# A change to a kernel

A Trainium2 kernel in raw Bass. Each change is traced through the code before it is run; then its result is given, and at the end why.

## The inputs

From the reference program:

~~~python
kernel_name = 'mk_perceiver_d1_seqx_r4_1a2707'
~~~

The reference program's inputs, by name, type and shape:

~~~text
x: float32 [4, 256, 256]
ctx_768: float32 [4, 4096, 192]
L0_xattn_wq: float32 [256, 256]
L0_xattn_bq: float32 [256]
L0_xattn_wk: float32 [256, 192]
L0_xattn_bk: float32 [256]
L0_xattn_wv: float32 [256, 192]
L0_xattn_bv: float32 [256]
L0_xattn_wo: float32 [256, 256]
L0_xattn_bo: float32 [256]
L0_attn_w_qkv: float32 [256, 768]
L0_attn_b_qkv: float32 [768]
L0_attn_w_out: float32 [256, 256]
L0_attn_b_out: float32 [256]
L0_ffn_Wr: float32 [256, 16]
L0_ffn_br: float32 [16]
L0_ffn_W1: float32 [16, 256, 1024]
L0_ffn_b1: float32 [16, 1024]
L0_ffn_W2: float32 [16, 1024, 256]
L0_ffn_b2: float32 [16, 256]
~~~

## The kernel

This version passes the check below. Parts that the changes do not touch are left out, as marked.

~~~python
from contextlib import ExitStack
import numpy as np
import concourse.bass as bass
from concourse import mybir
F32 = mybir.dt.float32
BF16 = mybir.dt.bfloat16
F32R = mybir.dt.float32r
U32 = mybir.dt.uint32
I32 = mybir.dt.int32
ACT = mybir.ActivationFunctionType
ALU = mybir.AluOpType
AX_X = mybir.AxisListType.X
P = 128
BATCH, SEQ, EMB = 4, 256, 256
KV, CTX = 4096, 192
HEADS, HD = 16, 16
TOK = BATCH * SEQ
TT = TOK // P
BT = SEQ // P
KE = EMB // P
# ... lines 21 to 30 left out
K_AT, Q_AT = (0, HD, NEG + NP), (0, HD, NEG + NP)
# ... lines 32 to 34 left out
ROOT_BITS = float(0x5F3759DF)
INVERSE_BITS = float(0x7EF311C7)
# ... lines 37 to 40 left out
H = P // 2
FULL, SPLIT = 17, 7
TILES = FULL + SPLIT
LAST = GROUPS - 1
# ... lines 45 to 52 stand in the diff
def split(j):
    return ORDER[j] >= FULL
def split_no(j):
    return sum(split(i) for i in range(j))
# ... lines 57 to 84 left out
LEAD_PIECES, FIRST_AT = lead_pieces()
FIRST_AT.update((2 * j - 23, [("v", 0, j)]) for j in range(12, KT // 2))
ONES_AT = {-33: 0, -27: 2, -21: 4}
S_BANKS = (0, 2)
# ... lines 89 to 95 stand in the diff
X_BANK, O_BANK = 6, 7
TOK_BANKS = (X_BANK, 0)
class Tally:
    def __init__(self, sem):
        self.sem, self.n = sem, 0
    def up(self):
        self.n += 1
        return self.sem
# ... lines 104 to 122 left out
    b, at = divmod(n + KT, NG * KT)
# ... lines 124 to 126 left out
    g, at = divmod(n + KT, KT)
    if at == KT - 3 and 0 <= g < GROUPS:
        jobs.append(("neg", g))
    g, at = divmod(n - KT, KT)
# ... lines 131 to 147 left out
        after = {job[0] for job in side_jobs(n + 1)} if n + 1 < STEPS else set()
# ... lines 149 to 174 left out
        self.nc, self.at = nc, at
    def tile(self, name, shape, dt=F32):
        n = int(np.prod(shape))
        size = (n * (2 if dt == BF16 else 4) + 31) // 32 * 32
        v = self.nc.alloc_sbuf_tensor_at(name, [P, n], dt, offset=self.at)[:, :]
        self.at += size
        assert self.at <= self.nc.sbuf_usable_end, (name, self.at)
        if len(shape) == 2:
            v = v.rearrange("p (a b) -> p a b", a=shape[0])
        elif len(shape) == 3:
            v = v.rearrange("p (a b c) -> p a b c", a=shape[0], b=shape[1])
        return v
def build(nc, a, out, scratch):
    ctx = ExitStack()
    with ctx:
        def semaphore(name):
            return ctx.enter_context(nc.semaphore(name))
        def semaphores(*names):
            return [semaphore(n) for n in names]
        psum = ctx.enter_context(nc.psum_tensor("psum", [P, 8 * CH], F32))
        def bank(i, n=1):
            return psum[:, i * CH:(i + n) * CH]
        sp_all = Space(nc, (nc.sbuf_base + 31) // 32 * 32)
        x = sp_all.tile("x", (TT, EMB))
        identf = sp_all.tile("identf", (P,))
# ... lines 200 to 254 left out
        xn3 = s3.tile("xn3", (TT, EMB))
# ... lines 256 to 262 left out
        row_no = s3.tile("row_no", (P,))
# ... lines 264 to 268 left out
        before = s3.tile("before", (P,), BF16)
# ... lines 270 to 283 left out
        both = s3.tile("both", (TT, BANKS), BF16)
# ... lines 285 to 316 left out
        s4 = Space(nc, routed)
# ... lines 318 to 342 left out
        placesf = s4.tile("placesf", (2, 2 * TT))
        in_tile = s4.tile("in_tile", (2 * TT, TILES))
        at_tile = s4.tile("at_tile", (2 * TT, TILES + 2 * LATE), F32R)
        gate_hi = s4.tile("gate_hi", (TT, 2), F32R)
        gate_lo = s4.tile("gate_lo", (TT, 2), F32R)
        late_parts = s4.tile("late_parts", (2 * LATE,))
        late_gate = s4.tile("late_gate", (LATE,))
        late_at = s4.tile("late_at", (LATE, TT))
        at_row = s4.tile("at_row", (2 * TT, P), F32R)
        spare = s4.tile("spare", (TILES,))
        second = s4.tile("second", (TILES,))
        from_row = s4.tile("from_row", (TILES,), U32)
        to_row = s4.tile("to_row", (TILES,), U32)
        w1s = [s4.tile(f"w1s{i}", (KE, HID)) for i in range(RING)]
        w2s = [s4.tile(f"w2s{i}", (HC, EMB)) for i in range(RING)]
        b1s = [s4.tile(f"b1s{i}", (HC,)) for i in range(RING)]
        xin = [s4.tile(f"xin{i}", (EMB,)) for i in range(XRING)]
        xTt = [s4.tile(f"xTt{i}", (KE, P)) for i in range(2)]
        hid = [s4.tile(f"hid{i}", (HC, P)) for i in range(2)]
# ... lines 362 to 367 stand in the diff
        ld_ctx = [semaphore(f"ld_ctx{c}") for c in range(NCH // 2)]
        ld_k = [semaphore(f"ld_k{i}") for i in range(FIRST_QUADS - 1)]
        ld_duo = [semaphore(f"ld_duo{i}") for i in range(2)]
        st_qk, pool_lo = semaphores("st_qk", "pool_lo")
# ... lines 372 to 397 left out
        pe_count, pe_rank, dve_owns, pe_owner, dve_owner, dve_atrow, pe_pair, dve_from, dve_to, pool_gate = semaphores(
            "pe_count", "pe_rank", "dve_owns", "pe_owner", "dve_owner", "dve_atrow", "pe_pair", "dve_from", "dve_to", "pool_gate")
        ld_w12 = [semaphore(f"ld_w12{i}") for i in range(RING)]
        ld_x = [semaphore(f"ld_x{i}") for i in range(XRING)]
        pe_x, dve_xT, pe_up, act_h, dve_h, pe_y, dve_y = semaphores(
            "pe_x", "dve_xT", "pe_up", "act_h", "dve_h", "pe_y", "dve_y")
        pe_third, dve_third, dve_root3, pool_rows3 = semaphores(
            "pe_third", "dve_third", "dve_root3", "pool_rows3")
        dve_attile, pool_attile = semaphores("dve_attile", "pool_attile")
        act_raw, dve_raw, pe_hid, pool_ends0 = semaphores("act_raw", "dve_raw", "pe_hid", "pool_ends0")
        st_y = [semaphore(f"st_y{i}") for i in range(YRING)]
        pe_gT, act_gT, pe_b2, dve_b2, dve_out, st_o = semaphores(
            "pe_gT", "act_gT", "pe_b2", "dve_b2", "dve_out", "st_o")
        ld_y = [semaphore(f"ld_y{b}") for b in range(BATCH)]
        st_zero, dve_late, dve_chosen, pe_late = semaphores("st_zero", "dve_late", "dve_chosen", "pe_late")
        pe_lategate = semaphore("pe_lategate")
# ... lines 414 to 429 left out
        def load_q(e, g):
# ... lines 431 to 436 left out
            for s in range(3):
                for i in range(2):
                    at = hg % 2 * 64 + i * 32
                    dst = queries[g % 3][64 * i + Q_AT[s]:64 * i + Q_AT[s] + HD].bitcast(F32)
# ... lines 441 to 444 left out
                    e.dma_start(dst, src).then_inc(ld_q[g % 3], 16)
        block = ctx.enter_context(nc.Block())
        @block.tensor
        def _(e):
# ... lines 449 to 775 left out
            def early(j):
                dst = bank(M_BANKS[j % 2])
# ... lines 778 to 841 left out
            def keep_busy(n, to):
                for _ in range(n):
                    e.matmul(bank(to)[:, 0:P], identb, identb, start=True, stop=True)
# ... lines 845 to 857 left out
            for i in range(1, PAIRS):
# ... lines 859 to 868 left out
                elif i == QK_AT:
                    for m in range(2 * KE):
                        qk_half(1, m, bank(m)).then_inc(pe_half, 1)
                elif i == V_AT:
# ... lines 873 to 889 left out
            keep_busy(6, L3_BANKS[1])
# ... lines 891 to 897 left out
            keep_busy(26, T3_BANKS[1])
            turn3(3)
            turn3(2)
            keep_busy(6, T3_BANKS[0])
# ... lines 902 to 911 left out
            keep_busy(28, 5)
# ... lines 913 to 918 left out
            keep_busy(40, 5)
            e.wait_ge(pool_gate, 1)
            e.matmul(bank(6)[:, 0:P], gate.rearrange("p t e -> p (t e)"), identf, start=True, stop=True).then_inc(pe_gT, 1)
            e.wait_ge(dve_owns, 1)
# ... lines 923 to 950 stand in the diff
                for n in loads:
                    e.wait_ge(ld_w12[n % RING], 48 * (n // RING + 1))
# ... lines 953 to 960 stand in the diff
                        e.wait_ge((act_h, dve_h)[hb], j - 1)
                    dst = bank(2 * (j % 2) + hb)
                    if split(j):
                        for k in range(KE):
                            for half in range(2):
                                rows = slice(half * H, half * H + H)
                                i = e.matmul(dst[rows], xTt[j % 2][:, k, rows], w1s[w[half]][:, k, hb * CH:(hb + 1) * CH],
                                             start=(k == 0), stop=(k == KE - 1))
                    else:
                        for q in range(HC // 2):
                            hc = hb * (HC // 2) + q
                            for k in range(KE):
                                i = e.matmul(dst[:, q * P:(q + 1) * P], w1s[w[0]][:, k, hc * P:(hc + 1) * P], xTt[j % 2][:, k],
                                             start=(k == 0), stop=(k == KE - 1))
                    i.then_inc(pe_up, 1)
            def turn_hidden(j):
                for hb in range(2):
                    e.wait_ge((act_raw, dve_raw)[hb], split_no(j) + 1)
                    for q in range(HC // 2):
                        at = (hb * (HC // 2) + q) * P
                        i = e.transpose(bank(2 * (j % 2) + hb)[:, q * P:(q + 1) * P], hid_raw[:, at:at + P], identf)
                    i.then_inc(pe_hid, 1)
            def down(j):
# ... lines 984 to 987 left out
                dst = bank(4 + j % 2)[:, 0:EMB]
                for hc in range(HC):
                    if hc == HC // 2:
                        e.wait_ge(dve_h, j + 1)
                    if split(j):
                        for half in range(2):
                            rows = slice(half * H, half * H + H)
                            i = e.matmul(dst[rows], hid[j % 2][:, hc, rows], w2s[w[half]][:, hc],
                                         start=(hc == 0), stop=(hc == HC - 1))
                    else:
                        i = e.matmul(dst, hid[j % 2][:, hc], w2s[w[0]][:, hc], start=(hc == 0), stop=(hc == HC - 1))
# ... lines 999 to 1008 stand in the diff
                    turn_hidden(s - 1)
            def to_tokens(i, late):
                t = e.matmul(bank(i // 2)[:, i % 2 * EMB:(i % 2 + 1) * EMB], at_row[:, late * TT + i].bitcast(F32),
                             yout[(TILES - LATE + late) % YRING], start=(late == 0), stop=(late == LATE - 1))
                if i % 2 and late == LATE - 1:
                    t.then_inc(pe_late, 1)
            e.wait_ge(dve_chosen, 4 * LATE)
            e.wait_ge(dve_y, TILES - 1)
            to_tokens(0, 0)
            to_tokens(2, 0)
            e.wait_ge(dve_y, TILES)
            for i in range(TT):
                for late in range(LATE):
# ... lines 1022 to 1024 left out
        def _(e):
# ... lines 1026 to 1029 left out
            def key_ones(place):
                for hh in range(2):
                    e.activation(keys[:, hh, place:place + 2],
                                 identf[:, 0:1].rearrange("p (a b) -> p a b", a=1).broadcast_to([P, 2, CH]),
# ... lines 1034 to 1039 left out
            def empty(job):
# ... lines 1041 to 1049 left out
                elif kind == "k":
# ... lines 1051 to 1056 left out
                elif kind == "kk":
# ... lines 1058 to 1062 left out
                elif kind == "v":
# ... lines 1064 to 1086 left out
            def ocopy(g):
# ... lines 1088 to 1090 left out
                e.activation(o_raw, bank(O_BANK)[:, 0:SEQ], ACT.Copy).then_inc(act_ocopy, 1)
            def ocopy2(p):
# ... lines 1093 to 1095 left out
                e.activation(o_raw2[2 if p == PAIRS - 1 else p % 2], bank(O_BANK)[:, 0:SEQ], ACT.Copy).then_inc(act_ocopy2, 1)
# ... lines 1097 to 1134 left out
            def neg_rows(p):
# ... lines 1136 to 1138 left out
                e.activation(neg_rows2[p % 2], bank(X_BANK)[:, 0:SEQ], ACT.Copy).then_inc(x_free, 1)
            def half(n):
# ... lines 1141 to 1148 left out
                else:
                    t = n - 3 * KE
                    i = e.activation(vals2_of[:, TT // 2 + t, :, 0:HD],
                                     bank(t)[:, 0:EMB].rearrange("p (h w) -> p h w", w=HD), ACT.Copy)
# ... lines 1153 to 1162 left out
            def row3():
                i = upper[0]
                e.wait_ge(dve_root3, 2)
                e.activation(xn3[:, i], x[:, i], ACT.Identity, scale=rstd[:, i:i + 1], bias=sq[:, i:i + 1]).then_inc(act_rows, 1)
            upper = range(TT // 2, TT)
            def turned3(b, n):
                e.wait_ge(pe_t3, n)
                e.activation(xT3[b].rearrange("p k t -> p (k t)"), bank(T3_BANKS[b]), ACT.Copy).then_inc(act_t3, 1)
# ... lines 1171 to 1174 left out
            def close_rest():
# ... lines 1176 to 1180 left out
                e.dma_start(total2[p // 2 % 2][rows],
                            raw[HD::32].rearrange("p (o t) -> p o t", o=1).broadcast_to([GH, HD, SEQ])).then_inc(land, 16)
# ... lines 1183 to 1201 left out
            turned3(1, 2)
            row3()
            turned3(3, 3)
            turned3(2, 4)
# ... lines 1206 to 1211 stand in the diff
                if split(j):
                    n = split_no(j)
                    if n:
                        e.wait_ge(pe_hid, 2 * n)
                    e.activation(hid_raw[:, 0:CH], src, ACT.Copy).then_inc(act_raw, 1)
# ... lines 1217 to 1225 left out
            by_pair = scratch["rows_y"][0:2 * TOK].rearrange("(c p i) e -> p c i e", c=2, i=TT)
            for i in range(YRING):
                e.wait_ge(st_y[i], y_stored(i, TILES - LATE))
            for b in range(BATCH):
                e.dma_start(picked[:, TT + b * BT:TT + (b + 1) * BT], by_pair[:, 1, b * BT:(b + 1) * BT]).then_inc(
                    ld_y[b], 16)
        @block.vector
        def _(e):
            own = Tally(dve_seq)
            def statistics(tiles):
# ... lines 1236 to 1243 left out
                e.tensor_scalar(half_var[:, sl], mv[:, sl, 1], EPS, -0.5, ALU.add, ALU.mult).then_inc(own.up(), 1)
            def root_first(tiles):
# ... lines 1246 to 1248 left out
                e.tensor_scalar(r.bitcast(I32), v.bitcast(I32), -0.5, ROOT_BITS, ALU.mult, ALU.add).then_inc(own.up(), 1)
                e.wait_ge(dve_seq, own.n)
                e.tensor_tensor(c, r, r, ALU.mult).then_inc(own.up(), 1)
                e.wait_ge(dve_seq, own.n)
                e.scalar_tensor_tensor(c, c, 2.0 * CUBE, h, ALU.mult, ALU.mult).then_inc(own.up(), 1)
                e.wait_ge(dve_seq, own.n)
                e.scalar_tensor_tensor(c, c, 1.25 / CUBE, c, ALU.add, ALU.mult).then_inc(own.up(), 1)
            def root_rest(tiles, last=None):
# ... lines 1257 to 1259 left out
                e.scalar_tensor_tensor(r, c, 1.875, r, ALU.add, ALU.mult).then_inc(own.up(), 1)
                e.wait_ge(dve_seq, own.n)
                e.tensor_tensor(c, r, r, ALU.mult).then_inc(own.up(), 1)
                e.wait_ge(dve_seq, own.n)
                e.tensor_tensor(c, c, h, ALU.mult).then_inc(own.up(), 1)
                e.wait_ge(dve_seq, own.n)
                e.scalar_tensor_tensor(r, c, 1.5, r, ALU.add, ALU.mult).then_inc(last if last else own.up(), 1)
# ... lines 1267 to 1269 left out
            def apply(xn, tiles, done):
                e.wait_ge(dve_seq, own.n)
                for i in tiles:
                    e.tensor_scalar(xn[:, i], x[:, i], mv[:, i, 0:1], rstd[:, i:i + 1],
                                    ALU.subtract, ALU.mult).then_inc(done, 1)
# ... lines 1275 to 1315 left out
            def guess(u):
# ... lines 1317 to 1320 left out
                e.tensor_scalar(inverse.bitcast(I32), total.bitcast(I32), -1.0, INVERSE_BITS, ALU.mult, ALU.add).then_inc(dve_guess, 1)
# ... lines 1322 to 1357 left out
            def add_third(qt):
# ... lines 1359 to 1361 left out
                e.tensor_tensor(x[:, i], bank(W_BANKS[qt])[:, 0:EMB], x[:, i], ALU.add).then_inc(dve_third, 1)
            def add_out2(b):
# ... lines 1364 to 1366 left out
                e.tensor_tensor(rows, bank(X_BANK).rearrange("p (t c) -> p t c", t=BT), rows, ALU.add).then_inc(x_free, 1)
            def add_last():
# ... lines 1369 to 1371 left out
                e.tensor_tensor(rows, bank(X_BANK).rearrange("p (t c) -> p t c", t=BT), rows, ALU.add).then_inc(x_free, 1)
                e.wait_ge(x_free, X_NO["out"] + 1)
            def add_last2():
                for qt in range(BT):
# ... lines 1376 to 1378 left out
                    e.tensor_tensor(x[:, i], bank(L3_BANKS[qt])[:, 0:EMB], x[:, i], ALU.add).then_inc(dve_lastx, 1)
# ... lines 1380 to 1415 left out
            e.scalar_tensor_tensor(sq[:, BT:], mv[:, BT:, 0], -1.0, rstd[:, BT:], ALU.mult, ALU.mult).then_inc(dve_root1, 1)
# ... lines 1417 to 1451 left out
            def logits(part):
# ... lines 1453 to 1455 left out
                e.tensor_tensor(logit[:, part * TT // 2:(part + 1) * TT // 2],
                                bank((X_BANK, O_BANK)[part])[:, 0:TT // 2 * BANKS].rearrange("p (t e) -> p t e", t=TT // 2),
                                over_tiles(br, TT // 2), ALU.add).then_inc(own.up(), 1)
            def choose(part):
# ... lines 1460 to 1470 left out
                for c in range(2):
                    e.tensor_tensor(hot[c][:, sl], over_tiles(bank_no, nt), over_banks(idxf[:, sl, c], nt),
                                    ALU.is_equal).then_inc(own.up(), 1)
                e.wait_ge(dve_seq, own.n)
                e.tensor_tensor(both[:, sl], hot[0][:, sl], hot[1][:, sl], ALU.add).then_inc(dve_both, 1)
# ... lines 1476 to 1519 left out
            e.scalar_tensor_tensor(sq[:, shifted], mv[:, shifted, 0], -1.0, rstd[:, shifted], ALU.mult, ALU.mult).then_inc(dve_root3, 1)
# ... lines 1521 to 1525 left out
            e.tensor_tensor(less, logit, top8[:, :, 0:1].broadcast_to([P, TT, BANKS]), ALU.subtract).then_inc(dve_sub, 1)
            e.tensor_tensor(less2, top8[:, :, 0:2], top8[:, :, 0:1].broadcast_to([P, TT, 2]), ALU.subtract).then_inc(dve_sub, 1)
            e.wait_ge(pe_count, 1)
            counts = bank(4)[:, 0:BANKS]
            e.tensor_tensor(filled, counts.rearrange("p (k e) -> p k e", k=1).broadcast_to([P, 2, BANKS]),
                            round_up.rearrange("p (k e) -> p k e", e=1).broadcast_to([P, 2, BANKS]),
                            ALU.add).then_inc(own.up(), 1)
# ... lines 1533 to 1539 left out
            for n, d in enumerate((1, 2, 4, 8)):
                dst = ends[n % 2]
                e.wait_ge(dve_seq, own.n)
                e.tensor_tensor(dst[:, :, BANKS:], src[:, :, BANKS:], src[:, :, BANKS - d:2 * BANKS - d],
                                ALU.add).then_inc(own.up(), 1)
                src = dst
# ... lines 1546 to 1548 left out
                elif n == 2:
                    e.reciprocal(prec, psumr).then_inc(own.up(), 1)
                elif n == 3:
                    e.tensor_tensor(gates, prob2, prec.rearrange("p (t o) -> p t o", o=1).broadcast_to([P, TT, 2]),
                                    ALU.mult).then_inc(dve_gates, 1)
            last_tile = src[:, :, BANKS:]
            e.tensor_tensor(halves, own_tiles[:, 1], own_tiles[:, 0], ALU.subtract).then_inc(own.up(), 1)
            e.tensor_scalar_mul(own_rows, own_tiles[:, 0], float(P)).then_inc(own.up(), 1)
            e.wait_ge(dve_seq, own.n - 2)
            e.tensor_tensor(start, last_tile, own_tiles, ALU.subtract).then_inc(own.up(), 1)
            e.tensor_scalar(ends_row, last_tile[:, 0], float(P), None, ALU.mult).then_inc(own.up(), 1)
            e.wait_ge(dve_seq, own.n - 1)
            e.tensor_tensor(back, start[:, 1], start[:, 0], ALU.subtract).then_inc(own.up(), 1)
            e.tensor_scalar_mul(start_row, start[:, 0], float(P)).then_inc(own.up(), 1)
            e.wait_ge(dve_seq, own.n - 1)
            e.tensor_scalar(twice, back, 2.0, -float(2 * SPLIT - 1), ALU.mult, ALU.add).then_inc(own.up(), 1)
            e.tensor_tensor(half_of, halves, bank_no, ALU.mult).then_inc(own.up(), 1)
            e.wait_ge(dve_seq, own.n - 1)
            e.tensor_tensor(back, back, twice, ALU.max).then_inc(own.up(), 1)
            e.scalar_tensor_tensor(owns[0], start_row, place_row[:, 0:1], bank_no, ALU.is_le, ALU.mult).then_inc(own.up(), 1)
            e.wait_ge(dve_seq, own.n - 1)
            e.tensor_scalar(leap, back, -float(H), float(H * (PLACES - 1)), ALU.mult, ALU.add).then_inc(own.up(), 1)
            e.scalar_tensor_tensor(owns[1], ends_row, place_row[:, 0:1], bank_no, ALU.is_le, ALU.mult).then_inc(own.up(), 1)
            e.scalar_tensor_tensor(owns[2], back, place_back[:, 0:1], half_of, ALU.is_equal, ALU.mult).then_inc(own.up(), 1)
# ... lines 1573 to 1576 left out
            e.tensor_tensor(owns[0], owns[0], owns[2], ALU.add).then_inc(own.up(), 1)
# ... lines 1578 to 1582 left out
            e.tensor_tensor(slot_of, rank, over_tiles(start_row), ALU.add).then_inc(own.up(), 1)
            e.wait_ge(dve_seq, own.n - 1)
            e.scalar_tensor_tensor(past, past, 0.0, over_tiles(leap), ALU.is_ge, ALU.mult).then_inc(own.up(), 1)
            e.wait_ge(pe_owner, 1)
            e.tensor_copy(owner[0:1], bank(2)[0:1, 0:len(LOADS)]).then_inc(dve_owner, 1)
            e.wait_ge(dve_seq, own.n)
            e.tensor_tensor(slot_of, slot_of, past, ALU.add).then_inc(own.up(), 1)
            e.wait_ge(dve_seq, own.n)
            e.tensor_tensor(selected, slot_of.rearrange("p t e -> p (t e)").rearrange("p (c n) -> p c n", c=1).broadcast_to(
                [P, 2, TT * BANKS]), hots.rearrange("p c t e -> p c (t e)"), ALU.mult).then_inc(own.up(), 1)
            e.wait_ge(dve_seq, own.n)
            e.tensor_reduce(slotf, selected.rearrange("p c (t e) -> p (c t) e", e=BANKS), AX_X, ALU.add).then_inc(own.up(), 1)
            e.wait_ge(dve_seq, own.n)
            e.tensor_copy(slot_i, slotf).then_inc(own.up(), 1)
            e.wait_ge(dve_seq, own.n)
            e.tensor_scalar(places[:, 0], slot_i, 7, None, ALU.logical_shift_right).then_inc(own.up(), 1)
            e.tensor_scalar(places[:, 1], slot_i, P - 1, None, ALU.bitwise_and).then_inc(own.up(), 1)
# ... lines 1600 to 1613 stand in the diff
            e.wait_ge(dve_seq, own.n)
            e.scalar_tensor_tensor(second, pair, -1.0, second, ALU.add, ALU.subtract).then_inc(own.up(), 1)
            e.wait_ge(dve_seq, own.n)
            e.tensor_scalar_max(from_row, second, 0.0).then_inc(dve_from, 1)
            e.scalar_tensor_tensor(spare, pair, 0.0, spare_no, ALU.is_equal, ALU.mult).then_inc(own.up(), 1)
            e.wait_ge(dve_seq, own.n)
            e.scalar_tensor_tensor(to_row, pair, -1.0, spare, ALU.add, ALU.add).then_inc(dve_to, 1)
            for i in range(TT // 2):
                e.wait_ge(pe_b2, i + 1)
                rows = x[:, 2 * i:2 * i + 2]
                e.tensor_tensor(rows, bank(B2_BANKS[i]).rearrange("p (t c) -> p t c", t=2), rows, ALU.add).then_inc(dve_b2, 1)
            at = [P, LATE, TT]
# ... lines 1626 to 1639 stand in the diff
                if split_no(j):
                    e.wait_ge(pe_hid, 2 * split_no(j))
                e.tensor_copy(hid_raw[:, CH:], bank(2 * (j % 2) + 1)).then_inc(dve_raw, 1)
            def hidden(j):
                if split(j):
                    e.wait_ge(pe_hid, 2 * split_no(j) + 2)
                else:
                    e.wait_ge(pe_up, 2 * j + 2)
                if j > 1:
                    e.wait_ge(pe_y, j - 1)
                for q in range(HC // 2):
                    hc = HC // 2 + q
                    for half in range(2 if split(j) else 1):
                        cols = slice(half * H, half * H + H) if split(j) else slice(0, P)
                        i = e.tensor_scalar(hid[j % 2][:, hc, cols], bank(2 * (j % 2) + 1)[:, q * P:(q + 1) * P][:, cols],
                                            b1s[load_of(j, half) % RING][:, hc:hc + 1], 0.0, ALU.add, ALU.max)
                i.then_inc(dve_h, 1)
            def result(j):
# ... lines 1658 to 1660 left out
                if j < TILES - LATE:
                    e.tensor_copy(yout[j % YRING], bank(4 + j % 2)[:, 0:EMB]).then_inc(dve_y, 1)
                else:
                    late = j - (TILES - LATE)
                    e.wait_ge(dve_late, 2)
                    e.tensor_scalar(yout[j % YRING], bank(4 + j % 2)[:, 0:EMB], late_gate[:, late:late + 1], None,
                                    ALU.mult).then_inc(dve_y, 1)
            def choose(late, part):
                e.wait_ge(dve_late, 1)
                at = [P, BT, P]
                some = slice(part * BT, part * BT + BT)
                e.tensor_tensor(at_row[:, late * TT:(late + 1) * TT][:, some],
                                late_at[:, late, some].rearrange("p (n o) -> p n o", o=1).broadcast_to(at),
                                row_no.rearrange("p (o r) -> p o r", o=1).broadcast_to(at), ALU.is_equal).then_inc(dve_chosen, 1)
            def weigh(b):
                e.wait_ge(ld_y[b], 32)
                for c in range(2):
                    for i in range(b * BT, (b + 1) * BT):
                        if c:
                            e.wait_ge(dve_seq, own.n - BT + 1)
                        e.scalar_tensor_tensor(x[:, i], picked[:, c * TT + i], gates[:, i, c:c + 1], x[:, i],
                                               ALU.mult, ALU.add).then_inc(own.up(), 1)
            def late_rows(b):
                e.wait_ge(pe_late, b + 1)
                e.wait_ge(dve_seq, own.n)
                rows = x[:, b * BT:(b + 1) * BT]
# ... lines 1687 to 1693 stand in the diff
                if s == TILES + 1:
                    weigh(0)
                    weigh(1)
                if s >= 2:
                    result(s - 2)
                if 1 <= s < TILES + 1 and split(s - 1):
                    hidden(s - 1)
                if 8 <= s < 8 + 4 * LATE:
# ... lines 1702 to 1708 left out
        def _(e):
# ... lines 1710 to 1770 left out
            def norm(u):
                o = o_close[:, u % KE]
                e.wait_ge(dve_guess, u + 1)
                for _ in range(3):
                    e.tensor_tensor(error, total, inverse, ALU.mult).then_inc(own.up(), 1)
                    e.wait_ge(pool_seq, own.n)
                    e.tensor_scalar(error, error, -1.0, 2.0, ALU.mult, ALU.add).then_inc(own.up(), 1)
                    e.wait_ge(pool_seq, own.n)
                    e.tensor_tensor(inverse, inverse, error, ALU.mult).then_inc(own.up(), 1)
                    e.wait_ge(pool_seq, own.n)
                e.tensor_tensor(o, o, inverse, ALU.mult).then_inc(pool_omul, 1)
                e.wait_ge(pool_omul, u + 1)
                e.tensor_scalar_add(o, o, bv[:, u % KE:u % KE + 1]).then_inc(pool_norm, 1)
            def add_out(b):
                e.wait_ge(act_s, done(("out", b)))
                rows = x[:, b * BT:(b + 1) * BT]
                e.tensor_tensor(rows, rows, otmp, ALU.add).then_inc(pool_xadd, 1)
            def add_bias(tiles, bias):
                for i in tiles:
                    e.tensor_tensor(x[:, i], x[:, i], bias, ALU.add).then_inc(pool_bias, 1)
# ... lines 1791 to 1796 left out
            e.tensor_copy(identb, identf).then_inc(pool_identb, 1)
# ... lines 1798 to 1849 left out
            def norm_two(u):
                o = o_close2[u // KE % 2][:, u % KE]
                e.wait_ge(dve_rec2, u + 1)
                e.tensor_tensor(o, o, inverse2, ALU.mult).then_inc(pool_omul2, 1)
# ... lines 1854 to 1857 left out
            for u in range(WIDE // 2):
# ... lines 1859 to 1862 left out
                if u in (KE * (BATCH - 1) - 2, KE * (BATCH - 1) - 1):
                    e.wait_ge(dve_root3, 1)
                    half = (u - KE * (BATCH - 1) + 2) * BT
                    for i in range(half, half + BT):
                        e.tensor_scalar(xn3[:, i], x[:, i], mv[:, i, 0:1], rstd[:, i:i + 1],
                                        ALU.subtract, ALU.mult).then_inc(pool_rows3, 1)
# ... lines 1869 to 1871 left out
            e.tensor_tensor(gate, hot[0], gates[:, :, 0:1].broadcast_to([P, TT, BANKS]), ALU.mult).then_inc(own.up(), 1)
            e.tensor_tensor(gtmp, hot[1], gates[:, :, 1:2].broadcast_to([P, TT, BANKS]), ALU.mult).then_inc(own.up(), 1)
            e.wait_ge(pool_seq, own.n)
            e.tensor_tensor(gate, gate, gtmp, ALU.add).then_inc(pool_gate, 1)
# ... lines 1876 to 1879 left out
            e.wait_ge(dve_attile, 1)
            for half in range(2):
                some = slice(half * TT, half * TT + TT)
                e.tensor_tensor(at_tile[:, some, 0:TILES], in_tile[:, some],
                                pair_no[:, some].rearrange("p (n o) -> p n o", o=1).broadcast_to([P, TT, TILES]),
                                ALU.mult).then_inc(pool_attile, 1)
            at = [P, 2, TT, LATE]
            for part, values in enumerate((gate_hi, gate_lo)):
                columns = slice(TILES + part * LATE, TILES + (part + 1) * LATE)
                e.tensor_tensor(at_tile[:, :, columns].rearrange("p (c t) n -> p c t n", c=2),
                                in_tile[:, :, FULL - LATE:FULL].rearrange("p (c t) n -> p c t n", c=2),
# ... lines 1891 to 1914 stand in the diff
        def _(e):
            def scatter_pair(f, c, part, landed):
                to = slot(4 * f + 2 * c)
                for i in range(2):
# ... lines 1919 to 1929 left out
            def store_quad(f):
                g, c = f // 2, f % 2 * 4
                for part in range(2):
                    e.wait_ge((split_high, split_low)[part], f + 1)
                    for i in range(2):
                        src = (key_high, key_low)[part][64 * i:64 * i + 64]
                        e.dma_start(scratch[("k_high", "k_low")[part]][g * 64:g * 64 + 64, (c + 2 * i) * CH:(c + 2 * i + 2) * CH],
                                    src.rearrange("p c k -> p (c k)").bitcast(F32)).then_inc(st_qk, 16)
            def store_two(q, part):
# ... lines 1939 to 1941 left out
                e.dma_start(scratch[("k_high", "k_low")[part]][at:at + P, 2 * p * CH:(2 * p + 2) * CH],
                            (key_high, key_low)[part].rearrange("p c k -> p (c k)").bitcast(F32)).then_inc(st_qk, 16)
            def load_duo(d):
# ... lines 1945 to 1952 left out
                for s in range(3):
                    for i in range(2):
                        at = 64 * i + K_AT[s]
                        row = g * 64 + 32 * i
                        e.dma_start(keys[at:at + HD, :, to:to + 2].bitcast(F32),
                                    scratch[("k_high", "k_low")[K_PART[s]]][row:row + 32, 2 * p * CH:(2 * p + 2) * CH]).then_inc(ld_duo[d % 2], 16)
# ... lines 1959 to 1961 left out
            def close_up(g, raw, dst, beside):
# ... lines 1963 to 1966 left out
                for j in range(GH):
                    if g == GROUPS + WIDE - 1 and j == GH - 1:
                        return
                    e.dma_start(dst[rows.start + HD * j:rows.start + HD * (j + 1), hg // 2],
                                raw[32 * j:32 * j + HD]).then_inc(ld_o[g % 2], 16)
                e.dma_start(beside[rows], raw[HD::32].rearrange("p (o t) -> p o t", o=1).broadcast_to([GH, HD, SEQ])).then_inc(ld_o[g % 2], 16)
            e.dma_start(x[:, 0:BT], a["x"][:, 0:BT]).then_inc(ld_tok0, 16)
            e.dma_start(identf, a["identf"]).then_inc(ld_const, 16)
# ... lines 1975 to 1985 left out
            for n in range(-LEAD, STEPS):
                if n == 4 - LEAD:
                    load_q(e, 1)
                    for dst, src in ((wo, "woT"), (bv, "bv"), (bo_bc, "bo"), (bk_two, "bk_two")):
                        e.dma_start(dst, a[src]).then_inc(ld_w, 16)
                for job in side_jobs(n - 2):
# ... lines 1992 to 1996 left out
                    elif job == ("q", KE - 1):
                        load_q(e, 2)
                        e.wait_ge(pool_q, KE + 1)
                        for name, src in (("q_high", query_high), ("q_low", query_low)):
                            e.dma_start(scratch[name].rearrange("(k p) t -> p k t", p=P), src.bitcast(F32)).then_inc(st_qk, 16)
# ... lines 2002 to 2021 left out
            for dst, src in ((wqkv, "w_qkv"), (bqkv, "b_qk"), (bo2, "b_out"), (hmask, "hmask"), (wmask, "wmask"),
                             (bv2, "b_v"), (wo2, "w_out")):
                e.dma_start(dst, a[src]).then_inc(ld_b, 16)
            e.wait_ge(act_ocopy, GROUPS)
            close_up(LAST, o_raw, o_close, total)
            for dst, src in ((wr, "Wr"), (br, "br"), (b2, "b2"), (bank_no, "bank_no"),
                             (round_up, "round_up"), (place_row, "place_row"), (place_back, "place_back"), (tile_no, "tile_no"),
                             (row_no, "row_no"), (pair_no, "pair_no"), (spare_no, "spare_no"), (before_f, "before"),
                             (eighths, "eighths")):
                e.dma_start(dst, a[src]).then_inc(ld_c, 16)
            e.dma_start(scratch["rows_y"][0:2 * TOK].rearrange("(c p) e -> p c e", p=P),
                        a["zeros"].rearrange("p (o e) -> p o e", o=1).broadcast_to([P, 2 * TT, EMB])).then_inc(st_zero, 16)
# ... lines 2034 to 2040 left out
            for part in range(2):
# ... lines 2042 to 2047 left out
                e.dma_start(scratch["rows_x"].rearrange("(p i) e -> p i e", i=TT)[:, sl], xn3[:, sl]).then_inc(st_rows, 16)
            def load_weights(n):
                i, j = n % RING, LOADS[n][1]
                if n >= RING:
                    e.wait_ge(pe_y, LOADS[n - RING][1] + 1)
# ... lines 2053 to 2059 stand in the diff
                e.dma_start(b1s[i], a["b1"][bass.ds(owns, 1)].rearrange("o p k -> p (o k)")).then_inc(ld_w12[i], 16)
            e.wait_ge(dve_owner, 1)
            for n in range(len(LOADS)):
                load_weights(n)
            by_pair = scratch["rows_y"][0:2 * TOK].rearrange("(c p i) e -> p c i e", c=2, i=TT)
            for i in range(YRING):
                e.wait_ge(st_y[i], y_stored(i, TILES - LATE))
            for b in range(BATCH):
                e.dma_start(picked[:, b * BT:(b + 1) * BT], by_pair[:, 0, b * BT:(b + 1) * BT]).then_inc(ld_y[b], 16)
# ... lines 2069 to 2072 left out
def layouts(i):
# ... lines 2074 to 2087 left out
    def spread(v):
        return np.ascontiguousarray(np.broadcast_to(v, (P,) + v.shape))
# ... lines 2090 to 2141 left out
def kernel(**inputs):
# ... lines 2143 to 2150 left out
    scratch = {}
    for name, n in (("rows_x", TOK), ("rows_y", 2 * TOK + TILES * P)):
        scratch[name] = nc.dram_tensor(name, (n, EMB), F32, kind="Internal").ap()
    for name, n, width in (("k_high", GROUPS * 64, KV), ("k_low", GROUPS * 64, KV), ("q_high", KE * P, TOK), ("q_low", KE * P, TOK)):
        scratch[name] = nc.dram_tensor(name, (n, width), F32, kind="Internal").ap()
# ... lines 2156 to 2158 left out
~~~

## The check

Each version is built for the chip and then run in the instruction-level simulator with its race detector on. The run must end, and the outputs must be finite and agree with the reference within bounds. A version can fail by a data race, a semaphore race, a deadlock, NaN or inf, wrong values, a read of memory that it has not written, or a refusal by the build. The simulator fills memory that was never written with NaN and refuses most reads of bytes that still belong to an earlier tile. The race detector takes semaphore waits and drains, with what follows from them, as order. Queue order serves between TensorE's matmuls and transposes, except in the row-tile case below; on another engine it does not order a compute instruction's write after an earlier compute instruction's read, whatever the distance. It also counts as data races, when nothing orders them, two engines on one PSUM bank and 32-partition quadrant, reads included; two matmuls from different row tiles of one tiling mode into one bank and quadrant; and two Pool instructions in which different Q7 cores both read or both write the same 16 partitions, the cores being counted from each operand's start partition. A wait on an engine's compute instruction covers its earlier compute instructions. Most reads of SBUF or PSUM bytes last written under another tensor's name are refused, padding included.

## Change 1, to the kernel above

~~~diff
--- before.py
+++ after.py
@@ -45,8 +45,10 @@
 PAIRS = BATCH * NG
 RING, XRING, YRING = 6, 5, 3
 LATE = 2
+NEAR = 2
+NEAR_BANKS = (0, 6)
 PLACES = 2 * TILES
-ORDER = [t for _s in range(SPLIT) for t in (2 * _s, 2 * _s + 1, FULL + _s)] + list(range(2 * SPLIT, FULL))
+ORDER = [0, 1] + [t for _s in range(SPLIT - 1) for t in (2 * _s + 2, 2 * _s + 3, FULL + _s)] + [FULL - 3, TILES - 1, FULL - 2, FULL - 1]
 LOADS = [(2 * _t + _h, _j) for _j, _t in enumerate(ORDER) for _h in range(1 if _t < FULL else 2)]
 def load_of(j, half=0):
     return LOADS.index((2 * ORDER[j] + half, j))
@@ -89,7 +91,7 @@
 T3_BANKS = (4, 5, 0, 1)
 BACK_BANK = 1
 L3_BANKS = (2, 3)
-B2_BANKS = (6, 7, 0, 1)
+B2_BANKS = (4, 7, 2, 3)
 M_BANKS = (4, 5, 6)
 LEAD_BANKS = (4, 6)
 W_BANKS = (4, 5)
@@ -362,6 +364,10 @@
         hid_raw = s4.tile("hid_raw", (HID,))
         yout = [s4.tile(f"yout{i}", (EMB,)) for i in range(YRING)]
         picked = s4.tile("picked", (2 * TT, EMB))
+        near = picked.rearrange("p a b -> p (a b)")[:, 0:NEAR * TT * P].rearrange("p (s i r) -> p s i r", s=NEAR, i=TT)
+        row_up = s4.tile("row_up", (2 * TT,))
+        near_row = s4.tile("near_row", (NEAR, 2 * TT))
+        near_at = s4.tile("near_at", (NEAR, TT))
         dve_seq, pool_seq = semaphores("dve_seq", "pool_seq")
         ld_tok0, ld_tok1, ld_const, ld_wk, ld_wq, ld_wv, ld_w, ld_b, ld_c = semaphores(
             "ld_tok0", "ld_tok1", "ld_const", "ld_wk", "ld_wq", "ld_wv", "ld_w", "ld_b", "ld_c")
@@ -923,28 +929,44 @@
             e.matmul(bank(2)[0:1, 0:len(LOADS)], ownerf, identf[:, 0:len(LOADS)], start=True, stop=True).then_inc(pe_owner, 1)
             e.wait_ge(act_gT, 1)
             for i in range(TT // 2):
+                if B2_BANKS[i] == 2:
+                    e.wait_ge(dve_owner, 1)
                 rows = slice(i * 2 * BANKS, (i + 1) * 2 * BANKS)
                 e.matmul(bank(B2_BANKS[i]), gT[rows], b2[rows], start=True, stop=True).then_inc(pe_b2, 1)
-            keep_busy(30, 5)
+            keep_busy(58, 5)
+            def near_rows(j):
+                e.wait_ge(dve_attile, j + 2)
+                for k in range(KE):
+                    for i in range(TT):
+                        t = e.matmul(bank(NEAR_BANKS[j])[:, k * P:(k + 1) * P], xn3[:, i, k * P:(k + 1) * P], near[:, j, i],
+                                     start=(i == 0), stop=(i == TT - 1))
+                t.then_inc(pe_gT, 1)
+            near_rows(0)
             for n in range(2 * TT):
                 e.wait_ge(pool_attile, n // TT + 1)
                 e.wait_ge(dve_atrow, n // TT + 1)
                 i = e.matmul(bank(5)[:, 0:TILES], at_row[:, n], at_tile[:, n, 0:TILES], start=(n == 0), stop=(n == 2 * TT - 1))
             i.then_inc(pe_pair, 1)
-            e.wait_ge(pool_attile, 4)
-            for n in range(2 * TT):
-                i = e.matmul(bank(4)[:, P:P + 2 * LATE], at_row[:, n], at_tile[:, n, TILES:], start=(n == 0), stop=(n == 2 * TT - 1))
-            i.then_inc(pe_lategate, 1)
-            keep_busy(56, 3)
+            near_rows(1)
+            def late_gates():
+                e.wait_ge(pool_attile, 4)
+                e.wait_ge(dve_to, 1)
+                for n in range(2 * TT):
+                    i = e.matmul(bank(5)[:, P:P + 2 * LATE], at_row[:, n], at_tile[:, n, TILES:],
+                                 start=(n == 0), stop=(n == 2 * TT - 1))
+                i.then_inc(pe_lategate, 1)
             def turn(j):
                 dst = bank(6 + j % 2)[:, 0:KE * P]
-                e.wait_ge(ld_x[j % XRING], 16 * (j // XRING + 1))
-                if j > 1:
-                    e.wait_ge(dve_xT, j - 1)
+                q = j - NEAR
+                e.wait_ge(ld_x[q % XRING], 16 * (q // XRING + 1))
+                if q > 1:
+                    e.wait_ge(dve_xT, q - 1)
+                elif q == 1:
+                    e.wait_ge(dve_b2, 2)
                 else:
-                    e.wait_ge(dve_b2, j + 1)
+                    e.wait_ge(act_gT, 1 + NEAR)
                 for k in range(KE):
-                    i = e.transpose(dst[:, k * P:(k + 1) * P], xin[j % XRING][:, k * P:(k + 1) * P], identf)
+                    i = e.transpose(dst[:, k * P:(k + 1) * P], xin[q % XRING][:, k * P:(k + 1) * P], identf)
                 i.then_inc(pe_x, 1)
             def weights(j):
                 loads = [load_of(j, half) for half in range(2 if split(j) else 1)]
@@ -953,8 +975,11 @@
                 return [n % RING for n in loads]
             def up(j):
                 w = weights(j)
-                e.wait_ge(dve_xT, j + 1)
-                if j < 2:
+                if j < NEAR:
+                    e.wait_ge(act_gT, j + 2)
+                else:
+                    e.wait_ge(dve_xT, j - NEAR + 1)
+                if j == 1:
                     e.wait_ge(dve_b2, TT // 2)
                 for hb in range(2):
                     if j > 1:
@@ -999,10 +1024,14 @@
                 i.then_inc(pe_y, 1)
             e.wait_ge(dve_from, 1)
             for s in range(TILES + 2):
-                if s < TILES:
+                if NEAR < s < TILES:
                     turn(s)
                 if 1 <= s < TILES + 1:
                     up(s - 1)
+                if s == 1:
+                    late_gates()
+                if s == NEAR:
+                    turn(s)
                 if s >= 2:
                     down(s - 2)
                 if 1 <= s < TILES + 1 and split(s - 1):
@@ -1206,6 +1235,10 @@
             probs()
             e.wait_ge(pe_gT, 1)
             e.activation(gT, bank(6)[:, 0:P], ACT.Copy).then_inc(act_gT, 1)
+            for j in range(NEAR):
+                e.wait_ge(pe_gT, j + 2)
+                e.activation(xTt[j].rearrange("p k t -> p (k t)"), bank(NEAR_BANKS[j])[:, 0:KE * P],
+                             ACT.Copy).then_inc(act_gT, 1)
             for j in range(TILES):
                 src = bank(2 * (j % 2))
                 e.wait_ge(pe_up, 2 * j + 1)
@@ -1600,14 +1633,29 @@
             e.wait_ge(dve_seq, own.n)
             e.tensor_copy(placesf, places).then_inc(own.up(), 1)
             e.wait_ge(dve_seq, own.n)
+            e.tensor_scalar_add(row_up, placesf[:, 1], 1.0).then_inc(own.up(), 1)
             at = [P, 2 * TT, TILES]
             e.tensor_tensor(in_tile, placesf[:, 0].rearrange("p (n o) -> p n o", o=1).broadcast_to(at),
                             tile_no.rearrange("p (o t) -> p o t", o=1).broadcast_to(at), ALU.is_equal).then_inc(dve_attile, 1)
             at = [P, TT, P]
+            e.wait_ge(dve_seq, own.n)
+            for j in range(NEAR):
+                e.scalar_tensor_tensor(near_row[:, j], placesf[:, 0], float(ORDER[j]), row_up,
+                                       ALU.is_equal, ALU.mult).then_inc(own.up(), 1)
+            e.wait_ge(dve_seq, own.n)
+            for j in range(NEAR):
+                e.scalar_tensor_tensor(near_at[:, j], near_row[:, j, 0:TT], -1.0, near_row[:, j, TT:2 * TT],
+                                       ALU.add, ALU.add).then_inc(own.up(), 1)
+            def find_near(j):
+                e.tensor_tensor(near[:, j], near_at[:, j].rearrange("p (n o) -> p n o", o=1).broadcast_to(at),
+                                row_no.rearrange("p (o r) -> p o r", o=1).broadcast_to(at), ALU.is_equal).then_inc(dve_attile, 1)
+            e.wait_ge(dve_seq, own.n)
+            find_near(0)
             for half in range(2):
                 some = slice(half * TT, half * TT + TT)
                 e.tensor_tensor(at_row[:, some], placesf[:, 1, some].rearrange("p (n o) -> p n o", o=1).broadcast_to(at),
                                 row_no.rearrange("p (o r) -> p o r", o=1).broadcast_to(at), ALU.is_equal).then_inc(dve_atrow, 1)
+            find_near(1)
             e.wait_ge(pe_pair, 1)
             pair = bank(5)[:, 0:TILES]
             e.tensor_scalar(second, pair, TOK + 0.5, float(TOK), ALU.is_gt, ALU.mult).then_inc(own.up(), 1)
@@ -1626,14 +1674,14 @@
             e.scalar_tensor_tensor(late_at, second[:, FULL - LATE:FULL].rearrange("p (n o) -> p n o", o=1).broadcast_to(at),
                                    1.0 / TT, eighths.rearrange("p (o i) -> p o i", o=1).broadcast_to(at),
                                    ALU.mult, ALU.subtract).then_inc(dve_late, 1)
-            e.wait_ge(pe_lategate, 1)
-            e.tensor_copy(late_parts, bank(4)[:, P:P + 2 * LATE]).then_inc(own.up(), 1)
-            e.wait_ge(dve_seq, own.n)
-            e.tensor_tensor(late_gate, late_parts[:, 0:LATE], late_parts[:, LATE:2 * LATE], ALU.add).then_inc(dve_late, 1)
+            def late_weights():
+                e.wait_ge(pe_lategate, 1)
+                e.tensor_copy(late_parts, bank(5)[:, P:P + 2 * LATE]).then_inc(own.up(), 1)
+                e.wait_ge(dve_seq, own.n)
+                e.tensor_tensor(late_gate, late_parts[:, 0:LATE], late_parts[:, LATE:2 * LATE], ALU.add).then_inc(dve_late, 1)
             def turned(j):
-                e.wait_ge(pe_x, j + 1)
-                if j > 1:
-                    e.wait_ge(pe_up, 2 * j - 2)
+                e.wait_ge(pe_x, j - NEAR + 1)
+                e.wait_ge(pe_up, 2 * j - 2)
                 e.tensor_copy(xTt[j % 2].rearrange("p k t -> p (k t)"), bank(6 + j % 2)[:, 0:KE * P]).then_inc(dve_xT, 1)
             def raw(j):
                 e.wait_ge(pe_up, 2 * j + 2)
@@ -1687,7 +1735,9 @@
                 e.tensor_tensor(rows, bank(b).rearrange("p (t c) -> p t c", t=BT), rows, ALU.add).then_inc(dve_out, 1)
             e.wait_ge(dve_b2, TT // 2)
             for s in range(TILES + 2):
-                if s < TILES:
+                if s == NEAR:
+                    late_weights()
+                if NEAR <= s < TILES:
                     turned(s)
                 if 1 <= s < TILES + 1:
                     (raw if split(s - 1) else hidden)(s - 1)
@@ -1891,24 +1941,25 @@
                                 values.bitcast(F32).rearrange("p t (c o) -> p c t o", o=1).broadcast_to(at),
                                 ALU.mult).then_inc(pool_attile, 1)
             def load_rows(j):
-                if j >= XRING:
-                    e.wait_ge(pe_x, j - XRING + 1)
-                e.indirect_dma_start(xin[j % XRING], None, scratch["rows_x"],
+                q = j - NEAR
+                if q >= XRING:
+                    e.wait_ge(pe_x, q - XRING + 1)
+                e.indirect_dma_start(xin[q % XRING], None, scratch["rows_x"],
                                      bass.IndirectOffsetOnAxis(ap=from_row[:, ORDER[j]:ORDER[j] + 1], axis=0)).then_inc(
-                    ld_x[j % XRING], 16)
+                    ld_x[q % XRING], 16)
             def store_rows(j):
                 e.wait_ge(dve_y, j + 1)
                 e.indirect_dma_start(scratch["rows_y"], bass.IndirectOffsetOnAxis(ap=to_row[:, ORDER[j]:ORDER[j] + 1], axis=0),
                                      yout[j % YRING], None).then_inc(st_y[j % YRING], 16)
             e.wait_ge(dve_from, 1)
             e.wait_ge(st_rows, 32)
-            for j in range(3):
+            for j in range(NEAR, NEAR + 3):
                 load_rows(j)
             e.wait_ge(dve_to, 1)
             e.wait_ge(st_zero, 16)
             for s in range(TILES + 2 - LATE):
-                if s + 3 < TILES:
-                    load_rows(s + 3)
+                if s + NEAR + 3 < TILES:
+                    load_rows(s + NEAR + 3)
                 if s >= 2:
                     store_rows(s - 2)
         @block.sync
@@ -2053,7 +2104,7 @@
                 if n == 2:
                     e.wait_ge(dve_from, 1)
                 elif n == 3:
-                    e.wait_ge(ld_x[1], 16)
+                    e.wait_ge(ld_x[0], 16)
                 owns = e.value_load(owner[0:1, n:n + 1], min_val=0, max_val=BANKS - 1)
                 e.dma_start(w1s[i], a["W1"][bass.ds(owns, 1)].rearrange("o p k n -> p (o k) n")).then_inc(ld_w12[i], 16)
                 e.dma_start(w2s[i], a["W2"][bass.ds(owns, 1)].rearrange("o p k n -> p (o k) n")).then_inc(ld_w12[i], 16)
~~~

### Trace

1. The hunks, in order.
- Constants: `NEAR = 2`, `NEAR_BANKS = (0, 6)`, a new `ORDER`, and so new `LOADS`.
- `B2_BANKS` goes from (6, 7, 0, 1) to (4, 7, 2, 3).
- SBUF: `near`, a view of `picked`; `row_up`, `near_row` and `near_at`, 64 + 128 + 64 bytes.
- TensorE: a `dve_owner` wait before the bank 2 bias matmul; `near_rows`; `late_gates` moved to bank 5 at s = 1; `turn` counts q = j - NEAR; `up` has new waits; turn(2) follows up(1).
- ScalarE: two copies from banks 0 and 6 to `xTt`, on `act_gT`.
- VectorE: selector arithmetic, `find_near`, `late_weights` moved to s = 2, `turned` from 2.
- Pool: `load_rows` in q, from tile 2. Sync: load 3 waits `ld_x[0]`.

2. `ORDER`. [0, 1], then (2,3,17), (4,5,18), ... (12,13,22), then [14, 23, 15, 16]: 2 + 18 + 4 = 24, every tile once. Splits fall at j = 4, 7, 10, 13, 16, 19, 21, never adjacent. The last two are tiles 15 and 16, which `second[:, FULL - LATE:FULL]` names. There are 31 loads. up(j) runs after down(j-2), and tiles j-1 and j hold at most 3 of 6 ring places, so `e.wait_ge(pe_y, LOADS[n - RING][1] + 1)` asks for nothing later than down(j-2). No cycle here.

3. Selector values. `row_up` is row + 1; `near_row` is (tile == ORDER[j]) * row_up; `near_at` is first - 1 + second, giving the row or -1. A token's two choices are different banks, and the near tiles 0 and 1 are full tiles with one owner each, so both cannot match one near tile. Shapes: 16 columns, then 8, then [P, 8, 128]. `find_near` closes over `at`, which is [P, TT, P] at both calls. Each same-engine read follows `e.wait_ge(dve_seq, own.n)`, as the Trainium skill's Vector page requires; `placesf` is waited for before `row_up`.

4. Near product. The matmul gives, per k, sum over p and i of `xn3[p, i, feature] * near[p, j, i, r]`: features on partitions and rows along the free dimension, which is what `xTt[:, k]` holds. Token order p*TT + i agrees with `rows_x` "(p i) e". Both operands are F32. An unused row becomes zero instead of token row 0, and `to_row` sends it to spare rows. The k groups run in sequence, so the second `start` clears bits of a finished sum only.

5. Who writes `near`, and is `xn3` still intact? `find_near(0)` and `find_near(1)` raise `dve_attile` to 2 and 3, and `near_rows(j)` waits j + 2. The view is under `picked`'s own name: 2048 elements of 4096, exactly `picked[:, 0:TT]`. The later DMA into it waits `st_y`, downstream of the near tiles' results. For `xn3`: it is allocated in `s3` before `row_no`, which stays live through `choose`, while `s4` starts at `routed`. Weight loads 0 and 1 wait only `dve_owner`, with no printed wait on `st_rows`, which fits weights that do not overlay `xn3`. The definition of `routed` is left out, as are the older occupants of `picked`'s bytes. No printed line shows a conflict.

6. Bias banks. The four matmuls use 32-row slices, so different row tiles, in four distinct banks. Bank 4: `counts` was read before `dve_owns`, already waited for. Bank 2: `owner` is read by `tensor_copy(owner...)`, whose `dve_owner` is waited for at i = 2; that also covers i = 3 in bank 3 and VectorE's reads before it. Queue order does not serve across row tiles of one tiling mode in one bank and quadrant; the `act_gT` and `dve_owner` waits order the earlier full-array writes in any case. The removed `keep_busy(56, 3)` would have overwritten the new bank 3 result; `keep_busy(58, 5)` touches bank 5 only.

7. Banks 0 and 6. ScalarE's earlier gT read of bank 6 precedes act_gT = 1. `pe_gT` runs 1, 2, 3 from TensorE alone, and ScalarE waits 1, 2, 3. up(0) writes banks 0 and 1 after act_gT >= 2; bank 1's older VectorE readers precede `dve_from`, waited for before the loop. up(1) waits act_gT >= 3 and all four `dve_b2`, freeing banks 2 and 3. down(0) follows up(1), so bank 4 is free too.

8. Turn counts. turn(2): q = 0, bank 6, waits act_gT >= 3. turn(3): q = 1, bank 7, waits dve_b2 >= 2, the bank 7 bias read. turn(4): q = 2, waits dve_xT >= 1, which is turned(2) reading bank 6. turn(23): q = 21, waits 20, which is turned(21) on bank 7. turned(2) waits pe_x 1 and pe_up 2, so up(0) has read `xTt[0]` before it is overwritten; turned(3) waits pe_up 4. ScalarE's write is ordered before VectorE's through up's `act_gT` wait.

9. Does bank 5 race between the late gates and down(1)? `late_gates` waits `dve_to`, which follows every read of `pair`, so its `start` and columns are safe. `late_weights` reads bank 5 at VectorE s = 2 before turned(2). TensorE s = 3 runs turn(3), then up(2), which waits dve_xT >= 1, then down(1). That wait covers the read. `choose` overwrites `at_row` from s = 8, after VectorE waited `pe_lategate`. Closed by `e.wait_ge(dve_xT, j - NEAR + 1)`.

10. Deadlock over the moved parts. VectorE reaches near 0, `at_row` and near 1 needing only `pe_owner`; TensorE then makes near 0, `pair`, near 1. VectorE takes `pe_pair`, and the bias matmuls precede it. At s = 1 TensorE does up(0) and `late_gates`, which needs pool_attile 4; Pool reaches that after `dve_attile` 1. At s = 2 VectorE waits `pe_lategate`, then pe_x 1, raised by turn(2) after up(1). up(1) needs only `act_gT`, `dve_b2` and weights. No cycle.

11. Row loads. Pool starts j = 2, 3, 4 (q 0, 1, 2), then s = 0 to 18 loads j = 5 to 23. q = 5 waits pe_x >= 1, after TensorE consumed `xin[0]`. Counts 16 * (q // 5 + 1) match. Sync's `ld_x[0]` >= 16 is met by q = 0 alone, since q = 5 is issued after turn(2) has waited that count. Load 3 depends on `dve_from` and `st_rows`, neither needing weights.

12. Remaining. ScalarE may read PSUM and write SBUF, and xTt is F32 throughout. VectorE's new selector operands are all SBUF. The three added tiles take 256 bytes; the total cannot be formed. The added `own.up()` calls do not upset relative waits, since those that follow count back only over instructions after them.

13. No fault was found in the printed lines. The riskiest access is the move of the late gates into bank 5 beside down(1), closed by up(2)'s `dve_xT` wait after `late_weights`. What remains is the unseen memory layout under `xn3` and `picked`. The forecast is that the version passes.

Verdict before the run: it passes the check (chance of passing: 84 in 100).

### Result

The version passed the check. It also gave the right result on a Trainium2 chip.

## Why change 1 passed

A near version failed with a data race:

~~~text
PsumBankConflict: PSUM bank conflict (core 0): Activation READ(psum) and the earlier PE WRITE(psum) both use PSUM bank 6, partitions 0-31, and nothing orders them: the earlier instruction is PE instruction #7988 and engine Activation is only synchronized with PE instructions through #7970.
Prior Instruction I-11027 :  PE Matmult out=[dt.float32@psum_set+3328:[[4096, 128], [1, 128]]] in=[dt.float32@picked_241_set+1152:[[4096, 128], [1, 128]], dt.float32@xn3_101_set+256:[[2048, 128], [1, 128]]] start_tensor_calc=False stop_tensor_calc=False tile_size=(128, 128) tile_position=(0, 0) 
[cut]
~~~

From that version to this one:

~~~diff
--- before.py
+++ after.py
@@ -47,4 +47,5 @@
 LATE = 2
 NEAR = 2
+NEAR_BANKS = (0, 6)
 PLACES = 2 * TILES
 ORDER = [0, 1] + [t for _s in range(SPLIT - 1) for t in (2 * _s + 2, 2 * _s + 3, FULL + _s)] + [FULL - 3, TILES - 1, FULL - 2, FULL - 1]
@@ -937,7 +938,6 @@
                 e.wait_ge(dve_attile, j + 2)
                 for k in range(KE):
-                    at = (j * KE + k) * P
                     for i in range(TT):
-                        t = e.matmul(bank(6)[:, at:at + P], xn3[:, i, k * P:(k + 1) * P], near[:, j, i],
+                        t = e.matmul(bank(NEAR_BANKS[j])[:, k * P:(k + 1) * P], xn3[:, i, k * P:(k + 1) * P], near[:, j, i],
                                      start=(i == 0), stop=(i == TT - 1))
                 t.then_inc(pe_gT, 1)
@@ -951,4 +951,5 @@
             def late_gates():
                 e.wait_ge(pool_attile, 4)
+                e.wait_ge(dve_to, 1)
                 for n in range(2 * TT):
                     i = e.matmul(bank(5)[:, P:P + 2 * LATE], at_row[:, n], at_tile[:, n, TILES:],
@@ -1237,5 +1238,5 @@
             for j in range(NEAR):
                 e.wait_ge(pe_gT, j + 2)
-                e.activation(xTt[j].rearrange("p k t -> p (k t)"), bank(6)[:, j * KE * P:(j + 1) * KE * P],
+                e.activation(xTt[j].rearrange("p k t -> p (k t)"), bank(NEAR_BANKS[j])[:, 0:KE * P],
                              ACT.Copy).then_inc(act_gT, 1)
             for j in range(TILES):
~~~

The easiest break is ScalarE copying near tile 0 while TensorE, with no wait between, goes on to near tile 1. `near_rows(1)` waits only for `dve_attile`, which VectorE raises, so nothing orders it after that copy. `NEAR_BANKS = (0, 6)` keeps it right: the copy reads bank 0 while tile 1 is summed in bank 6. ScalarE's older read of bank 6, for `gT`, ends before `e.wait_ge(act_gT, 1)` lets TensorE pass.

The near version put both products in `bank(6)`, at `at = (j * KE + k) * P`. Its message decodes exactly: psum +3328 is 6 * 512 + 256, so j = 1, k = 0; `picked` +1152 is 1024 + 128, so j = 1, i = 1. The Activation read is likely the j = 0 copy: #7988 is 18 past #7970, which fits 16 pair matmuls and two near ones. Disjoint columns did not help.

The rule is the message's, one PSUM bank with partitions 0-31, and the Trainium skill's PSUM page agrees: bank and quadrant, not address. That page has such a collision raise an error and corrupt reads on trn2; the near version on a chip is not run.

The other added line, `e.wait_ge(dve_to, 1)`, keeps the late gates' writes to bank 5 after VectorE's last reads of `pair`; no message shows that race.

The trace in hindsight. Step 7 comes nearest: it follows banks 0 and 6 and closes the `gT` read, `up(0)` and the bank 0 reuse. It never states the deciding pair, the tile 0 copy beside `near_rows(1)`, and step 13 names bank 5 as riskiest instead. Step 9 does close the other changed line, with `dve_to`.

Step 10 says "needing only `pe_owner`"; VectorE also passes `e.wait_ge(pe_count, 1)` earlier on that path. The no-cycle finding stands by the run. The other numbers recount correctly.

Step 5 rested on left-out lines for `routed` and older bytes under `picked`; step 12 could not form the space total. The pass settles those in the simulator, and the chip run gave the right result too.

To carry over. When a second product is added beside a copy of the first, check whether the next TensorE write can share the bank and quadrant still being read by another engine; disjoint columns do not separate them, a different bank or a wait does.
